# A change to a kernel

A Trainium2 kernel in raw Bass. Each change is traced through the code before it is run; then its result is given, and at the end why.

## The inputs

From the reference program:

~~~python
kernel_name = 'mk_seq_postln_d1_jaxref_r4_92fd38'
_drawn_inputs = setup_inputs
def setup_inputs(seed: int=0):
    np.random.seed(seed)
    _w = jnp.asarray
    def _L0_attn_setup():
        import jax, jax.numpy as jnp
        import numpy as np
        EMBED_DIM = 256
        PROJ_DIM = 64
        key = jax.random.key(seed)
        kx, kq, kk = jax.random.split(key, 3)
        x = jax.random.normal(kx, (8, 1024, EMBED_DIM), dtype=jnp.float32)
        scale = 1.0 / PROJ_DIM ** 0.5
        q_proj = jax.random.normal(kq, (EMBED_DIM, PROJ_DIM), dtype=jnp.float32) * scale
        k_proj = jax.random.normal(kk, (EMBED_DIM, PROJ_DIM), dtype=jnp.float32) * scale
        return {'x': x, 'q_proj': q_proj, 'k_proj': k_proj}
    _L0_attn_in = _L0_attn_setup()
    def _L0_ffn_setup():
        import jax, jax.numpy as jnp
        import numpy as np
        B, S, D, H, E, F, K = (2, 256, 256, 16, 8, 1024, 2)
        EPS = 1e-05
        def _layernorm(x, g, b):
            mu = jnp.mean(x, axis=-1, keepdims=True)
            var = jnp.mean(jnp.square(x - mu), axis=-1, keepdims=True)
            return (x - mu) * jax.lax.rsqrt(var + EPS) * g + b
        key = jax.random.key(seed)
        ks = jax.random.split(key, 12)
        w = lambda k, shape: jax.random.normal(k, shape, dtype=jnp.float32) * 0.02
        return {'x': jax.random.normal(ks[0], (B, S, D), dtype=jnp.float32), 'ln1_g': jnp.ones((D,), jnp.float32), 'ln1_b': jnp.zeros((D,), jnp.float32), 'ln2_g': jnp.ones((D,), jnp.float32), 'ln2_b': jnp.zeros((D,), jnp.float32), 'Wq': w(ks[1], (D, D)), 'Wk': w(ks[2], (D, D)), 'Wv': w(ks[3], (D, D)), 'Wo': w(ks[4], (D, D)), 'Wg': w(ks[5], (D, E)), 'W1': w(ks[6], (E, D, F)), 'b1': jnp.zeros((E, F), jnp.float32), 'W2': w(ks[7], (E, F, D)), 'b2': jnp.zeros((E, D), jnp.float32)}
    _L0_ffn_in = _L0_ffn_setup()
    _d = {'L0_attn_x': _L0_attn_in['x'], 'L0_attn_q_proj': _L0_attn_in['q_proj'], 'L0_attn_k_proj': _L0_attn_in['k_proj'], 'L0_ffn_ln1_g': _L0_ffn_in['ln1_g'], 'L0_ffn_ln1_b': _L0_ffn_in['ln1_b'], 'L0_ffn_ln2_g': _L0_ffn_in['ln2_g'], 'L0_ffn_ln2_b': _L0_ffn_in['ln2_b'], 'L0_ffn_Wq': _L0_ffn_in['Wq'], 'L0_ffn_Wk': _L0_ffn_in['Wk'], 'L0_ffn_Wv': _L0_ffn_in['Wv'], 'L0_ffn_Wo': _L0_ffn_in['Wo'], 'L0_ffn_Wg': _L0_ffn_in['Wg'], 'L0_ffn_W1': _L0_ffn_in['W1'], 'L0_ffn_b1': _L0_ffn_in['b1'], 'L0_ffn_W2': _L0_ffn_in['W2'], 'L0_ffn_b2': _L0_ffn_in['b2']}
    _x0 = _d['L0_attn_x']
    _d['L0_attn_x'] = jax.random.normal(jax.random.fold_in(jax.random.key(seed), 1), (1, 4096, 256), dtype=_x0.dtype)
    del _x0
    return _d
def setup_inputs(seed=0):
    import zlib
    import numpy as np
    out = dict(_drawn_inputs(seed))
    spreads = {'L0_ffn_ln1_g': (1.0, 0.6),
     'L0_ffn_ln1_b': (0.0, 0.8),
     'L0_ffn_ln2_g': (1.0, 0.6),
     'L0_ffn_ln2_b': (0.0, 0.409),
     'L0_ffn_b1': (0.0, 0.618),
     'L0_ffn_b2': (0.0, 0.1)}
    factors = {'L0_ffn_Wq': 8.0, 'L0_ffn_Wk': 8.0}
    for name, (base, spread) in spreads.items():
        noise = np.random.default_rng([zlib.crc32(name.encode()), seed]).standard_normal(out[name].shape)
        drawn = base * np.exp(spread * noise) if base else spread * noise
        out[name] = jnp.asarray(drawn.astype(out[name].dtype))
    for name, factor in factors.items():
        out[name] = (out[name] * factor).astype(out[name].dtype)
    return out
~~~

## The kernel

This version passes the check below. Parts that the changes do not touch are left out, as marked.

~~~python
import concourse.bass as bass
from concourse import mybir
from concourse.alu_op_type import AluOpType as ALU
from contextlib import ExitStack
F32 = mybir.dt.float32
F32R = mybir.dt.float32r
BF16 = mybir.dt.bfloat16
F16 = mybir.dt.float16
U32 = mybir.dt.uint32
I32 = mybir.dt.int32
ACT = mybir.ActivationFunctionType
AX = mybir.AxisListType
ds = bass.ds
P = 128
TOKENS, D = 4096, 256
HALVES = D // P
TILES = TOKENS // P
CHUNK = 512
CHUNKS = TOKENS // CHUNK
TPC = CHUNK // P
PROJ = 64
HEADS, DH = 16, 16
# ... lines 23 to 29 stand in the diff
PAIRS = TPC // 2
PARTS = 2
Q_PARTS = (0, 0, 1)
K_PARTS = (0, 1, 0)
SROWS = len(Q_PARTS) * DH
MROWS = 2
# ... lines 36 to 39 left out
SIDE = TOKENS // 2
# ... lines 41 to 54 left out
VISITS = ((0, 0, CHUNK),) + tuple((p, lo, lo + HALF) for p in range(1, 7) for lo in (0, HALF)) + ((7, 0, CHUNK),)
# ... lines 56 to 71 left out
    return max(n for n, (pair, lo, hi) in enumerate(VISITS) if pair == t // 2)
# ... lines 73 to 80 left out
class Chain:
    def __init__(self, eng, sem):
        self.eng, self.sem, self.base, self.n = eng, sem, 0, 0
    def enter(self, it, per):
        self.outer, self.per, self.before = self.base, per, self.n
        self.base, self.n = self.base + self.n + it * per, 0
    def leave(self, rounds):
        assert self.n == self.per, (self.n, self.per)
        self.base, self.n = self.outer, self.before + self.per * rounds
# ... lines 90 to 92 left out
    def wait(self):
        self.eng.wait_ge(self.sem, self.base + self.n)
def linear_attention(nc, dram, keep):
    with ExitStack() as ctx:
        def sb(name, shape, dt=F32):
            return ctx.enter_context(nc.sbuf_tensor(name, shape, dt))
        def ps(name, shape, dt=F32):
            return ctx.enter_context(nc.psum_tensor(name, shape, dt))
        def sem(name):
            return ctx.enter_context(nc.semaphore(name))
# ... lines 103 to 123 left out
        tr_ps = banks[:, 0:2, :]
# ... lines 125 to 155 left out
        def _(sp):
# ... lines 157 to 167 left out
            sp.sem_inc(parts_free, 2)
            stored = [0, 0]
            for it in range(CHUNKS // 2):
                for b in range(2):
# ... lines 172 to 194 left out
                    sp.sem_inc(parts_free, 1)
            sp.wait_ge(x1_out, 16 * CHUNKS)
        @block.gpsimd
        def _(pool):
# ... lines 199 to 201 left out
            nc.gpsimd.affine_select(out=ident[:, :], in_=ident[:, :], compare_op=ALU.not_equal, fill=1.0,
                                    base=0, pattern=[[-1, P]], channel_multiplier=1).then_inc(consts_set, 1)
            nc.gpsimd.memset(kv[:, D:D + 1], 1.0).then_inc(consts_set, 1)
            pool.dma_start(gain1[:, :], dram["ln1_g"].rearrange("(j p) -> p j", p=P), allow_slow_non_contiguous=True).then_inc(affine_in, 16)
            pool.dma_start(bias1[:, :], dram["ln1_b"].rearrange("(j p) -> p j", p=P), allow_slow_non_contiguous=True).then_inc(affine_in, 16)
            for c in range(CHUNKS):
                pool.wait_ge(hn_ready, c + 1)
                for t in range(TPC):
                    at = TPC * c + t
                    nc.gpsimd.tensor_scalar(x_all[:, at, :], x_all[:, at, :], mean_var[:, c % 2, t, 0:1],
                                            rstd[:, c % 2, 0, t:t + 1], ALU.subtract, ALU.mult).then_inc(x1_ready, 1)
        @block.tensor
        def _(pe):
            pe.sem_inc(x_in_free, 2)
# ... lines 216 to 224 left out
            def features(c, b, more):
# ... lines 226 to 242 left out
                pe.sem_inc(x_in_free, 1)
# ... lines 244 to 294 left out
        def _(act):
            act.preload_act_table(ACT.Exp)
            with act.Fori(0, CHUNKS // 2) as it:
                for b in range(2):
                    c = it * 2 + b
                    act.wait_ge(xT_in_psum, c + 1)
                    for j in range(HALVES):
                        nc.scalar.activation(xT[:, b, j, :], tr_ps[:, j, :], ACT.Copy).then_inc(xT_ready, 1)
                    act.wait_ge(feat_in_psum, c + 1)
                    nc.scalar.activation(k_feat[:, b, :, :], kf_ps, ACT.Exp).then_inc(feat_ready, 1)
                    nc.scalar.activation(q_feat[:, ds(c * CHUNK, CHUNK)], qf_ps, ACT.Exp).then_inc(feat_ready, 1)
# ... lines 306 to 343 left out
        def _(dve):
            ch = Chain(dve, dve_chain)
            dve.wait_ge(consts_set, 4)
            with dve.Fori(0, CHUNKS) as c:
                dve.wait_ge(kv_in_psum, c + 1)
                nc.vector.tensor_tensor(kv[:, 0:D], kv[:, 0:D], kv_ps, ALU.add).then_inc(kv_added, 1)
# ... lines 350 to 362 left out
            def variance(c):
# ... lines 364 to 373 left out
                nc.vector.tensor_scalar(std[:, 0, :], var, EPS, None, ALU.add).then_inc(var_ready, 1)
                nc.vector.tensor_scalar(std[:, 1, :], var, 1.0 + EPS, EPS * EPS, ALU.mult, ALU.add).then_inc(var_ready, 1)
# ... lines 376 to 408 left out
            for c in range(CHUNKS):
# ... lines 410 to 423 left out
                if c < DIFF_CHUNKS:
                    dve.wait_ge(high_ready, parts_before(c) + 5)
                    nc.vector.tensor_tensor(parts[:, c % 2, 4, 1, :].rearrange("p (j t) -> p j t", j=HALVES), k_diff[:, :, :],
                                            parts[:, c % 2, 4, 0, :].bitcast(F32).rearrange("p (j t) -> p j t", j=HALVES),
                                            ALU.subtract).then_inc(low_ready, 1)
def softmax_attention(nc, dram, keep):
    with ExitStack() as ctx:
        def sb(name, shape, dt=F32):
            return ctx.enter_context(nc.sbuf_tensor(name, shape, dt))
        def ps(name, shape, dt=F32):
            return ctx.enter_context(nc.psum_tensor(name, shape, dt))
        def sem(name):
            return ctx.enter_context(nc.semaphore(name))
# ... lines 437 to 468 left out
        def _(sp):
            def load_head(h, par):
                for side, at in ((0, 0), (1, TOP_ROW)):
                    for n, part in enumerate(K_PARTS):
                        sp.dma_start(k_ring[at + DH * n:at + DH * n + DH, ds(par, 1), :].bitcast(F32).rearrange("r a k -> r (a k)"),
                                     dram["ks"][part, ds(h * DH, DH), side, :]).then_inc(head_in, 16)
                for j, at in ((0, 0), (1, TOP_ROW)):
                    for n, part in enumerate(K_PARTS):
                        sp.dma_start(kd_ring[at + DH * n:at + DH * n + DH, ds(par, 1), :].bitcast(F32).rearrange("r a k -> r (a k)"),
                                     dram["kd"][part, ds(h * DH, DH), j, :]).then_inc(head_in, 16)
            def load_q(h, qc, buf):
                for at in (0, TOP_ROW):
                    for n, part in enumerate(Q_PARTS):
                        sp.dma_start(q_stage[at + DH * n:at + DH * n + DH, ds(buf * CHUNK, CHUNK)].bitcast(F32),
                                     dram["qs"][part, ds(h * DH, DH), ds(qc * CHUNK, CHUNK)]).then_inc(q_in, 16)
            def rows(n, buf):
# ... lines 485 to 496 left out
            def store(n, h, qc):
# ... lines 498 to 500 left out
                sp.dma_start(dram["z"][ds(h * CHUNKS + qc, 1), :], ctx_stage[DH:O_COLS, :]).then_inc(ctx_out, 16)
            sp.sem_inc(ctx_out, 2 * 16)
# ... lines 503 to 532 left out
        def _(pool):
# ... lines 534 to 539 left out
            pool.sem_inc(o_summed, 1)
            def copy_v(h, par):
                ch.inc(nc.gpsimd.tensor_copy(v_here[:, par, :, 0:DH], v_all[:, :, ds(h * DH, DH)]))
                ch.wait()
                pool.sem_inc(v_ready, 1)
            def split_max(n):
                pool.wait_ge(max_ready, n)
                pool.wait_ge(tile_max_done, n + 1)
                nc.gpsimd.tensor_tensor(neg_max[:, :], no_max[:, :], tile_max[:, :], ALU.subtract).then_inc(max_split, 1)
                nc.gpsimd.tensor_tensor(max_parts[:, 0, 0:TPC], no_max[:, :], tile_max[:, :], ALU.subtract).then_inc(max_split, 1)
# ... lines 550 to 552 left out
            def sum_o(n):
                pool.wait_ge(o_aligned, n * (16 * (P // SQ - 1)) + 16 * (P // SQ - 1))
                pool.wait_ge(ctx_out, n * (2 * 16) + 2 * 16)
                nc.gpsimd.tensor_tensor(ctx_stage[:, :], o_here[0:O_COLS, :], o_groups[:, 0, :], ALU.add).then_inc(o_added, 1)
                pool.wait_ge(o_added, n * 2 + 1)
                nc.gpsimd.tensor_tensor(ctx_stage[:, :], ctx_stage[:, :], o_groups[:, 1, :], ALU.add).then_inc(o_added, 1)
                pool.wait_ge(o_added, n * 2 + 2)
                nc.gpsimd.tensor_tensor(ctx_stage[:, :], ctx_stage[:, :], o_groups[:, 2, :], ALU.add).then_inc(o_summed, 1)
# ... lines 561 to 568 left out
            nc.gpsimd.tensor_tensor(neg_max[:, :], no_max[:, :], tile_max[:, :], ALU.subtract).then_inc(max_split, 1)
            nc.gpsimd.tensor_tensor(max_parts[:, 0, 0:TPC], no_max[:, :], tile_max[:, :], ALU.subtract).then_inc(max_split, 1)
# ... lines 571 to 576 left out
            with pool.Fori(0, HEADS // 2 - 1) as pair:
                ch.enter(pair, 2)
                for par in range(2):
                    h = pair * 2 + par
                    pool.wait_ge(pv_done, (h + 1) * (CHUNKS * len(VISITS)))
                    pool.sem_inc(pool_passed, 1)
# ... lines 583 to 595 left out
        def _(pe):
# ... lines 597 to 635 left out
            def values(i, visit):
                par = i // CHUNKS % 2
                pair, lo, hi = VISITS[visit]
# ... lines 639 to 762 left out
        def _(dve):
# ... lines 764 to 767 left out
            def plain(n, r):
                qt, j = PLAIN[r] // KCH, PLAIN[r] % KCH
                for k in range(2):
                    g = n * BLOCKS + plain_at(r) + k
                    dve.wait_ge(m_done, g + 1)
                    nc.vector.tensor_reduce(unit_max[:, n % 2, qt, 2 * j + k:2 * j + k + 1], m_ps[:, g % 3, :],
                                            AX.X, ALU.max).then_inc(m_read, 1)
            def partners(n, u):
                dve.wait_ge(s_read, diff_place(n, u) + 1)
                for k in range(2):
                    g, j = n * BLOCKS + PARTNER_AT[u] + k, 1 - k
                    dve.wait_ge(m_done, g + 1)
                    dve.sem_inc(dve_passed, 1)
                    nc.vector.tensor_tensor_reduce(excess[:, u, j, :], m_ps[:, g % 3, :], excess[:, u, j, :], 1.0, LEAST,
                                                   ALU.add, ALU.max, unit_max[:, n % 2, u, 2 * j:2 * j + 1]).then_inc(m_read, 1)
            def tile_maxima(n):
                dve.wait_ge(m_read, n * BLOCKS + BLOCKS)
                nc.vector.tensor_reduce(tile_max[:, :], unit_max[:, n % 2, :, :], AX.X, ALU.max).then_inc(tile_max_done, 1)
# ... lines 786 to 811 left out
def row_statistics(nc, dve, ch, stats, mean_var, std, rstd, var_ready, std_ready, n):
# ... lines 813 to 815 left out
    nc.vector.tensor_scalar(std[:, :], mean_var[:, :, 1], EPS, None, ALU.add).then_inc(var_ready, 1)
# ... lines 817 to 819 left out
def output_projection(nc, dram, keep):
    with ExitStack() as ctx:
        def sb(name, shape, dt=F32):
            return ctx.enter_context(nc.sbuf_tensor(name, shape, dt))
        def sem(name):
            return ctx.enter_context(nc.semaphore(name))
# ... lines 826 to 833 left out
        banks = ctx.enter_context(nc.psum_tensor("banks_o", [P, 8, CHUNK], F32))
# ... lines 835 to 886 left out
        def _(pool):
            for c in range(CHUNKS):
                pool.wait_ge(x2_ready, c + 1)
                own = slice(TPC * c, TPC * c + TPC)
                nc.gpsimd.tensor_tensor(x1[:, own, :], x1[:, own, :], x2[:, own, :], ALU.add).then_inc(x1_added, 1)
        @block.vector
        def _(dve):
# ... lines 894 to 904 left out
            for c in range(CHUNKS):
# ... lines 906 to 908 left out
                nc.vector.tensor_tensor(x2[:, TPC * c:TPC * c + TPC, :], att_ps[:, c % 2, :, :],
                                        x1[:, TPC * c:TPC * c + TPC, :], ALU.add).then_inc(x2_ready, 1)
# ... lines 911 to 913 left out
def routing(nc, dram, keep):
    with ExitStack() as ctx:
        def sb(name, shape, dt=F32):
            return ctx.enter_context(nc.sbuf_tensor(name, shape, dt))
        def sem(name):
            return ctx.enter_context(nc.semaphore(name))
# ... lines 920 to 926 left out
        mT = sb("mT", [P, 2, HALVES, CHUNK])
# ... lines 928 to 935 left out
        banks = ctx.enter_context(nc.psum_tensor("banks_r", [P, 6, CHUNK], F32))
        tr_ps = banks[:, 0:4, :].rearrange("p (b j) n -> p b j n", b=2)
        logit_ps = banks[:, 4:6, 0:TPC * EXPERTS]
# ... lines 939 to 941 left out
        logits_done, logits_kept, shifted_ready, exp_ready = (
            sem("logits_done"), sem("logits_kept"), sem("shifted_ready"), sem("exp_ready"))
        zeros_set, zeros_out = sem("zeros_set"), sem("zeros_out")
        dve_chain = sem("dve_chain_r")
        block = ctx.enter_context(nc.Block())
        @block.sync
# ... lines 948 to 957 stand in the diff
                           allow_slow_non_contiguous=True).then_inc(affine_in, 16)
            pool.dma_start(bias2[:, :], dram["ln2_b"].rearrange("(j p) -> p j", p=P),
                           allow_slow_non_contiguous=True).then_inc(affine_in, 16)
            nc.gpsimd.memset(zeros[:, :, :], 0.0).then_inc(zeros_set, 1)
            for c in range(CHUNKS):
                pool.wait_ge(hn_ready, c + 1)
# ... lines 964 to 1014 left out
        def _(dve):
            ch = Chain(dve, dve_chain)
            def do(ins):
                ch.inc(ins)
                ch.wait()
# ... lines 1020 to 1032 left out
            nc.vector.tensor_tensor(logits[:, :, :], logits[:, :, :], top_logit[:, :].unsqueeze(2).to_broadcast(wide),
                                    ALU.subtract).then_inc(shifted_ready, 1)
# ... lines 1035 to 1049 left out
def dispatch(nc, dram, keep):
    with ExitStack() as ctx:
        def sb(name, shape, dt=F32):
            return ctx.enter_context(nc.sbuf_tensor(name, shape, dt))
        def sem(name):
            return ctx.enter_context(nc.semaphore(name))
        hn, chosen_at, slot_of, tile_expert = keep["v_all"], keep["chosen_at"], keep["slot_of"], keep["tile_expert"]
        w1_in, w2_in = keep["w1_in"], keep["w2_in"]
        w1_high, w1_low, w2_high, w2_low = keep["w1_high"], keep["w1_low"], keep["w2_high"], keep["w2_low"]
        NT = SLOT_TILES + 1
        earlier = sb("earlier", [P, P])
        ones = sb("ones", [P, P])
        count_i = sb("count_i_d", [P, NT], I32)
        count = sb("count_d", [P, NT])
        picks = sb("picks", [P, TOP, TILES, EXPERTS])
        both = sb("both", [P, TILES, EXPERTS])
# ... lines 1066 to 1073 stand in the diff
        slot_f = sb("slot_f", [P, TOP, TILES])
        over = sb("over", [P, NT, EXPERTS])
        expert_f = sb("expert_f", [P, NT])
        counts_ps = ctx.enter_context(nc.psum_tensor("counts_ps", [P, 2, CHUNK], F32))
        within_ps = counts_ps[:, 0, 0:TILES * EXPERTS].rearrange("p (t e) -> p t e", e=EXPERTS)
        total_ps = counts_ps[:, 1, 0:TILES * EXPERTS].rearrange("p (t e) -> p t e", e=EXPERTS)
        consts_ready, both_ready, counted, slots_ready = (
            sem("consts_ready_d"), sem("both_ready"), sem("counted"), sem("slots_ready"))
        scattered = sem("scattered")
        dve_chain, w_in = sem("dve_chain_d"), sem("w_in")
        block = ctx.enter_context(nc.Block())
        @block.sync
# ... lines 1086 to 1094 stand in the diff
            nc.gpsimd.iota(count_i[:, :], [[1, NT]], base=0, channel_multiplier=0).then_inc(consts_ready, 1)
            nc.gpsimd.memset(ones[:, :], 1.0).then_inc(consts_ready, 1)
            pool.wait_ge(consts_ready, 2)
            nc.gpsimd.tensor_copy(count[:, :], count_i[:, :]).then_inc(consts_ready, 1)
            nc.gpsimd.affine_select(out=earlier[:, :], in_=ones[:, :], compare_op=ALU.is_gt, fill=0.0,
                                    base=0, pattern=[[1, P]], channel_multiplier=-1).then_inc(consts_ready, 1)
            pool.wait_ge(slots_ready, 1)
            for t in range(TILES):
                for n in range(TOP):
                    nc.gpsimd.indirect_dma_start(
                        dram["slots"], bass.IndirectOffsetOnAxis(slot_of[:, t, n:n + 1], 0), hn[:, t, :], None
                    ).then_inc(scattered, 16)
            pool.wait_ge(scattered, 16 * TOP * TILES)
# ... lines 1108 to 1116 left out
        def _(dve):
            ch = Chain(dve, dve_chain)
            def do(ins):
                ch.inc(ins)
                ch.wait()
            dve.wait_ge(consts_ready, 4)
            experts_row = count[:, 0:EXPERTS].unsqueeze(1)
            for n in range(TOP):
                do(nc.vector.tensor_tensor(picks[:, n, :, :], experts_row.to_broadcast([P, TILES, EXPERTS]),
                                           chosen_at[:, :, n].unsqueeze(2).to_broadcast([P, TILES, EXPERTS]),
                                           ALU.is_equal))
            nc.vector.tensor_tensor(both[:, :, :], picks[:, 0, :, :], picks[:, 1, :, :], ALU.add).then_inc(both_ready, 1)
            dve.wait_ge(counted, 2)
            ch.inc(nc.vector.tensor_scalar(totals[:, :, :], total_ps, 1.0, None, ALU.mult))
            do(nc.vector.tensor_scalar(sums[:, 0, :, :], total_ps, 1.0, None, ALU.mult))
            now, far = 0, 1
            while far < TILES:
                ch.inc(nc.vector.tensor_scalar(sums[:, 1 - now, 0:far, :], sums[:, now, 0:far, :], 1.0, None, ALU.mult))
                do(nc.vector.tensor_tensor(sums[:, 1 - now, far:TILES, :], sums[:, now, far:TILES, :],
                                           sums[:, now, 0:TILES - far, :], ALU.add))
# ... lines 1137 to 1154 stand in the diff
                do(nc.vector.tensor_tensor(picks[:, n, :, :], picks[:, n, :, :], rank[:, :, :], ALU.mult))
                do(nc.vector.tensor_reduce(slot_f[:, n, :], picks[:, n, :, :], AX.X, ALU.add))
                do(nc.vector.tensor_scalar(slot_of[:, :, n], slot_f[:, n, :], 1.0, None, ALU.mult))
            do(nc.vector.tensor_tensor(over[:, :, :], tile_end[:, :].unsqueeze(1).to_broadcast([P, NT, EXPERTS]),
                                       count[:, :].unsqueeze(2).to_broadcast([P, NT, EXPERTS]), ALU.is_le))
            do(nc.vector.tensor_reduce(expert_f[:, :], over[:, :, :], AX.X, ALU.add))
# ... lines 1161 to 1174 stand in the diff
        def sb(name, shape, dt=F32):
            return ctx.enter_context(nc.sbuf_tensor(name, shape, dt))
        def sem(name):
            return ctx.enter_context(nc.semaphore(name))
# ... lines 1179 to 1210 stand in the diff
        def per_tile(body):
            def run(eng):
                body(0, 0, True)
                with eng.Fori(0, (SLOT_TILES - 1) // 2) as it:
                    for n in range(2):
                        body(eng.snap(it * 2 + (n + 1)), (n + 1) % 2, False)
            return run
        assert SLOT_TILES % 2 == 1
        @block.sync
        def _(sp):
# ... lines 1221 to 1230 stand in the diff
                             ).then_inc(bias_full[b], 16)
                sp.dma_start(b2_here[:, b, :], dram["b2"][ds(e, 1), :].to_broadcast([P, D])).then_inc(bias_full[b], 16)
            def load(j, b, first):
                load_rows(j, b)
                if first:
                    return
# ... lines 1237 to 1254 stand in the diff
                           allow_slow_non_contiguous=True).then_inc(affine_in, 16)
            pool.dma_start(bias2[:, :], dram["ln2_b"].rearrange("(j p) -> p j", p=P),
                           allow_slow_non_contiguous=True).then_inc(affine_in, 16)
            nc.gpsimd.memset(zero[:, :], 0.0).then_inc(zero_set, 1)
# ... lines 1259 to 1291 stand in the diff
            pe.sem_inc(hidden_used, 4)
            pe.sem_inc(rows_used, 2)
# ... lines 1294 to 1300 stand in the diff
            def up(j, b, f):
                pe.wait_ge(low_done, j * FT + (f + 1))
                for half in range(HALVES):
                    for n, (w, m) in enumerate(((w1_high, m_high), (w1_high, m_low), (w1_low, m_high))):
                        last = nc.tensor.matmul(h_ps[:, f % 2, :], w[:, b, half, f, :], m[:, b, half, :],
                                                start=(half == 0 and n == 0), stop=(half == HALVES - 1 and n == 2))
                last.then_inc(h_done, 1)
# ... lines 1308 to 1323 stand in the diff
                    up(j, b, f)
                    if f >= 2:
                        down(j, b, f - 2)
                    elif not first:
                        down(j - 1, 1 - b, FT - 2 + f)
                    if f == 4:
                        turn(j + 1, 1 - b)
                pe.wait_ge(h_done, j * FT + FT)
                pe.sem_inc(ups_done, 1)
            turn(0, 0)
            per_tile(tile)(pe)
            for f in range(FT - 2, FT):
                down(SLOT_TILES - 1, (SLOT_TILES - 1) % 2, f)
        @block.scalar
# ... lines 1338 to 1344 stand in the diff
                for half in range(HALVES):
                    nc.scalar.activation(mT[:, half, :], tr_ps[:, half, :], ACT.Identity, bias=bias2[:, half:half + 1],
                                         scale=gain2[:, half:half + 1]).then_inc(mT_ready, 1)
# ... lines 1348 to 1355 stand in the diff
                for f in range(FT):
                    act.wait_ge(h_done, j * FT + (f + 1))
                    nc.scalar.activation(h_ps[:, f % 2, :], h_ps[:, f % 2, :], ACT.Gelu_apprx_tanh,
                                         bias=b1_here[:, b, f:f + 1]).then_inc(h_read, 1)
                    act.wait_ge(h_read, j * FT + (f + 1))
                    act.wait_ge(hidden_used, j * FT + (f + 1))
                    nc.scalar.activation(hidden_high[:, f % 4, :], h_ps[:, f % 2, :], ACT.Copy).then_inc(high_done, 1)
                    if f == 4 and not first:
# ... lines 1364 to 1367 left out
                    if f == FT - 1 and not first:
                        act.wait_ge(stored, j * 16)
                        act.sem_inc(y_free, 1)
            split_rows(0, 0)
            per_tile(tile)(act)
            store(SLOT_TILES - 1)
            act.wait_ge(stored, SLOT_TILES * 16)
        @block.vector
        def _(dve):
            def low_rows(j, b):
                dve.wait_ge(m_high_ready, j + 1)
                nc.vector.tensor_tensor(m_low[:, b, :, :], mT[:, :, :], m_high[:, b, :, :].bitcast(F32), ALU.subtract
                                        ).then_inc(m_ready, 1)
# ... lines 1381 to 1400 stand in the diff
def combine(nc, dram, keep):
    with ExitStack() as ctx:
        def sb(name, shape, dt=F32):
            return ctx.enter_context(nc.sbuf_tensor(name, shape, dt))
        def sem(name):
            return ctx.enter_context(nc.semaphore(name))
        acc, slot_of, share = keep["x_all"], keep["slot_of"], keep["chosen_share"]
        gathered = sb("gathered", [P, 2, TPC, TOP, D])
        sum_here = sb("sum_here", [P, 2, TPC, D])
# ... lines 1410 to 1437 left out
        def _(dve):
# ... lines 1439 to 1451 left out
            for c in range(CHUNKS):
                b = c % 2
                dve.wait_ge(rows_in[b], (c // 2 + 1) * (16 * TPC * TOP))
# ... lines 1455 to 1471 left out
                nc.vector.tensor_scalar(std[:, b, :], mean_var[:, :, 1], EPS, None, ALU.add).then_inc(var_ready, 1)
# ... lines 1473 to 1480 left out
def program(nc, dram):
    def left(stack, name, shape, dt=F32):
        return stack.enter_context(nc.sbuf_tensor(name, shape, dt))
    def right(stack, name, shape, dt=F32):
        return stack.enter_context(nc.sbuf_tensor(name, shape, dt, side="right"))
    with ExitStack() as whole:
        keep = {
# ... lines 1488 to 1493 left out
            "chosen_share": left(whole, "chosen_share", [P, TILES, TOP]),
            "slot_of": left(whole, "slot_of", [P, TILES, TOP], U32),
            "tile_expert": left(whole, "tile_expert", [P, SLOT_TILES + 1], U32),
        }
        with ExitStack() as through_routing:
            keep["v_all"] = right(through_routing, "v_all", [P, TILES, D])
            with ExitStack() as first:
                keep["x_all"] = left(first, "x_all", [P, TILES, D])
                linear_attention(nc, dram, keep)
            softmax_attention(nc, dram, keep)
# ... lines 1504 to 1511 stand in the diff
                keep[name] = left(whole, name, [P, 2, FT, D], F32R)
            dispatch(nc, dram, keep)
        experts(nc, dram, keep)
        combine(nc, dram, keep)
_INS = ["x", "q_proj", "k_proj", "ln1_g", "ln1_b", "ln2_g", "ln2_b", "Wq", "Wk", "Wv", "Wo", "Wg", "W1", "b1", "W2", "b2"]
_OF = {"x": "L0_attn_x", "q_proj": "L0_attn_q_proj", "k_proj": "L0_attn_k_proj"}
def kernel(**inputs):
# ... lines 1519 to 1522 left out
    arrays, dram = {}, {}
    for name in _INS:
        a = np.ascontiguousarray(inputs[_OF.get(name, "L0_ffn_" + name)])
        arrays["in_" + name] = a
        dram[name] = nc.dram_tensor("in_" + name, a.shape, F32, kind="ExternalInput").ap()
    dram["qs"] = nc.dram_tensor("qs_dram", (PARTS, D, TOKENS), F32).ap()
    dram["ks"] = nc.dram_tensor("ks_dram", (PARTS, D, 2, SIDE), F32).ap()
    dram["kd"] = nc.dram_tensor("kd_dram", (PARTS, D, 2, KD_COLS), F32).ap()
    dram["ctx"] = nc.dram_tensor("ctx_dram", (CHUNKS, HEADS, DH, CHUNK), F32).ap()
# ... lines 1532 to 1539 stand in the diff
    return r.results[0]["out_0"]
~~~

## The check

Each version is built for the chip and then run in the instruction-level simulator with its race detector on. The run must end, and the outputs must be finite and agree with the reference within bounds. A version can fail by a data race, a semaphore race, a deadlock, NaN or inf, wrong values, a read of memory that it has not written, or a refusal by the build. The simulator fills memory that was never written with NaN and refuses most reads of bytes that still belong to an earlier tile. The race detector takes semaphore waits and drains, with what follows from them, as order. Queue order serves between TensorE's matmuls and transposes, except in the row-tile case below; on another engine it does not order a compute instruction's write after an earlier compute instruction's read, whatever the distance. It also counts as data races, when nothing orders them, two engines on one PSUM bank and 32-partition quadrant, reads included; two matmuls from different row tiles of one tiling mode into one bank and quadrant; and two Pool instructions in which different Q7 cores both read or both write the same 16 partitions, the cores being counted from each operand's start partition. A wait on an engine's compute instruction covers its earlier compute instructions. Most reads of SBUF or PSUM bytes last written under another tensor's name are refused, padding included.

## Change 1, to the kernel above

~~~diff
--- before.py
+++ after.py
@@ -23,7 +23,10 @@
 EXPERTS, FF = 8, 1024
 FT = FF // P
 TOP = 2
-SLOT_TILES = (TOP * TOKENS + EXPERTS * (CHUNK - 1)) // CHUNK
+ROWS_E = 256
+TPE = ROWS_E // P
+SLOT_TILES = (TOP * TOKENS + EXPERTS * (ROWS_E - 1)) // ROWS_E
+MOST_TILES = TOKENS // ROWS_E
 EPS = 1e-5
 Z_EPS = 1e-8
 QK_BANKS = 3
@@ -948,10 +951,10 @@
         def _(sp):
             sp.dma_start(w_g[:, :, :], dram["Wg"].rearrange("(j p) e -> p j e", p=P)).then_inc(router_in, 16)
             sp.wait_ge(zeros_set, 1)
-            with sp.Fori(0, SLOT_TILES + 1) as j:
+            with sp.Fori(0, (SLOT_TILES + 1) * ROWS_E // CHUNK) as j:
                 sp.dma_start(dram["slots"][ds(j * CHUNK, CHUNK), :].rearrange("(t p) d -> p t d", p=P), zeros[:, :, :]
                              ).then_inc(zeros_out, 16)
-            sp.wait_ge(zeros_out, 16 * (SLOT_TILES + 1))
+            sp.wait_ge(zeros_out, 16 * ((SLOT_TILES + 1) * ROWS_E // CHUNK))
         @block.gpsimd
         def _(pool):
             pool.dma_start(gain2[:, :], dram["ln2_g"].rearrange("(j p) -> p j", p=P),
@@ -1066,8 +1069,9 @@
         totals = sb("totals", [P, TILES, EXPERTS])
         sums = sb("sums", [P, 2, TILES, EXPERTS])
         rank = sb("rank", [P, TILES, EXPERTS])
-        starts = sb("starts", [P, EXPERTS])
+        starts = sb("starts", [P, MOST_TILES])
         table = sb("table", [P, EXPERTS, EXPERTS])
+        reached = sb("reached", [P, EXPERTS, MOST_TILES])
         tiles_of = sb("tiles_of", [P, EXPERTS])
         tile_end = sb("tile_end", [P, EXPERTS])
         base = sb("base", [P, EXPERTS])
@@ -1086,9 +1090,9 @@
         def _(sp):
             sp.wait_ge(slots_ready, 1)
             e = sp.value_load(tile_expert[0:1, 0:1], min_val=0, max_val=EXPERTS - 1)
-            sp.dma_start(w1_in[:, :, :], dram["W1"][ds(e, 1), :, :].rearrange("a (j p) f -> p (a j) f", p=P)
+            sp.dma_start(w1_in[:, 0, :, :], dram["W1"][ds(e, 1), :, :].rearrange("a (j p) f -> p (a j) f", p=P)
                          ).then_inc(w_in, 16)
-            sp.dma_start(w2_in[:, :, :], dram["W2"][ds(e, 1), :, :].rearrange("a (p t) d -> (a p) t d", t=FT)
+            sp.dma_start(w2_in[:, 0, :, :], dram["W2"][ds(e, 1), :, :].rearrange("a (p t) d -> (a p) t d", t=FT)
                          ).then_inc(w_in, 16)
         @block.gpsimd
         def _(pool):
@@ -1137,18 +1141,18 @@
                 now, far = 1 - now, far * 2
             do(nc.vector.tensor_tensor(rank[:, :, :], sums[:, now, :, :], totals[:, :, :], ALU.subtract))
             do(nc.vector.tensor_tensor(rank[:, :, :], rank[:, :, :], within_ps, ALU.add))
-            do(nc.vector.tensor_scalar(starts[:, :], count[:, 0:EXPERTS], float(CHUNK), None, ALU.mult))
-            square = [P, EXPERTS, EXPERTS]
-            do(nc.vector.tensor_tensor(table[:, :, :], sums[:, now, TILES - 1, :].unsqueeze(2).to_broadcast(square),
-                                       starts[:, :].unsqueeze(1).to_broadcast(square), ALU.is_gt))
-            do(nc.vector.tensor_reduce(tiles_of[:, :], table[:, :, :], AX.X, ALU.add))
+            do(nc.vector.tensor_scalar(starts[:, :], count[:, 0:MOST_TILES], float(ROWS_E), None, ALU.mult))
+            square, oblong = [P, EXPERTS, EXPERTS], [P, EXPERTS, MOST_TILES]
+            do(nc.vector.tensor_tensor(reached[:, :, :], sums[:, now, TILES - 1, :].unsqueeze(2).to_broadcast(oblong),
+                                       starts[:, :].unsqueeze(1).to_broadcast(oblong), ALU.is_gt))
+            do(nc.vector.tensor_reduce(tiles_of[:, :], reached[:, :, :], AX.X, ALU.add))
             do(nc.vector.tensor_tensor(table[:, :, :], experts_row.to_broadcast(square),
                                        count[:, 0:EXPERTS].unsqueeze(2).to_broadcast(square), ALU.is_le))
             do(nc.vector.tensor_tensor(table[:, :, :], table[:, :, :], tiles_of[:, :].unsqueeze(1).to_broadcast(square),
                                        ALU.mult))
             do(nc.vector.tensor_reduce(tile_end[:, :], table[:, :, :], AX.X, ALU.add))
             do(nc.vector.tensor_tensor(base[:, :], tile_end[:, :], tiles_of[:, :], ALU.subtract))
-            do(nc.vector.tensor_scalar(base[:, :], base[:, :], float(CHUNK), None, ALU.mult))
+            do(nc.vector.tensor_scalar(base[:, :], base[:, :], float(ROWS_E), None, ALU.mult))
             do(nc.vector.tensor_tensor(rank[:, :, :], rank[:, :, :],
                                        base[:, :].unsqueeze(1).to_broadcast([P, TILES, EXPERTS]), ALU.add))
             for n in range(TOP):
@@ -1161,14 +1165,14 @@
             do(nc.vector.tensor_scalar(tile_expert[:, :], expert_f[:, :], float(EXPERTS - 1), None, ALU.min))
             dve.sem_inc(slots_ready, 1)
             dve.wait_ge(w_in, 32)
-            w1 = w1_in[:, :, :].rearrange("p j (i t) -> p j t i", t=FT)
+            w1 = w1_in[:, 0, :, :].rearrange("p j (i t) -> p j t i", t=FT)
             for half in range(HALVES):
                 ch.inc(nc.vector.tensor_scalar(w1_high[:, 0, half, :, :], w1[:, half, :, :], 1.0, None, ALU.mult))
-            do(nc.vector.tensor_scalar(w2_high[:, 0, :, :], w2_in[:, :, :], 1.0, None, ALU.mult))
+            do(nc.vector.tensor_scalar(w2_high[:, 0, :, :], w2_in[:, 0, :, :], 1.0, None, ALU.mult))
             for half in range(HALVES):
                 ch.inc(nc.vector.tensor_tensor(w1_low[:, 0, half, :, :], w1[:, half, :, :],
                                                w1_high[:, 0, half, :, :].bitcast(F32), ALU.subtract))
-            do(nc.vector.tensor_tensor(w2_low[:, 0, :, :], w2_in[:, :, :], w2_high[:, 0, :, :].bitcast(F32),
+            do(nc.vector.tensor_tensor(w2_low[:, 0, :, :], w2_in[:, 0, :, :], w2_high[:, 0, :, :].bitcast(F32),
                                        ALU.subtract))
 def experts(nc, dram, keep):
     with ExitStack() as ctx:
@@ -1179,32 +1183,32 @@
         ident, tile_expert = keep["ident"], keep["tile_expert"]
         gain2 = sb("gain2_e", [P, HALVES])
         bias2 = sb("bias2_e", [P, HALVES])
-        rows = sb("rows_e", [P, 2, TPC, D])
-        mT = sb("mT_e", [P, HALVES, CHUNK])
-        m_high = sb("m_high", [P, 2, HALVES, CHUNK], F32R)
-        m_low = sb("m_low", [P, 2, HALVES, CHUNK], F32R)
+        rows = sb("rows_e", [P, 2, TPE, D])
+        mT = sb("mT_e", [P, HALVES, ROWS_E])
+        m_high = sb("m_high", [P, 2, HALVES, ROWS_E], F32R)
+        m_low = sb("m_low", [P, 2, HALVES, ROWS_E], F32R)
         w1_in, w2_in = keep["w1_in"], keep["w2_in"]
         w1_high, w1_low, w2_high, w2_low = keep["w1_high"], keep["w1_low"], keep["w2_high"], keep["w2_low"]
         b1_here = sb("b1_here", [P, 2, FT])
         b2_here = sb("b2_here", [P, 2, D])
         zero = sb("zero", [P, 1])
-        hidden_high = sb("hidden_high", [P, 4, CHUNK], F32R)
-        hidden_low = sb("hidden_low", [P, 4, CHUNK], F32R)
-        y_out = sb("y_out", [P, TPC, D])
-        h_ps = ctx.enter_context(nc.psum_tensor("h_ps", [P, 2, CHUNK], F32))
-        y_ps = ctx.enter_context(nc.psum_tensor("y_ps", [P, 2, 2, CHUNK], F32))
-        tr_ps = ctx.enter_context(nc.psum_tensor("tr_ps", [P, 2, CHUNK], F32))
+        hidden_high = sb("hidden_high", [P, 4, ROWS_E], F32R)
+        hidden_low = sb("hidden_low", [P, 4, ROWS_E], F32R)
+        y_out = sb("y_out", [P, TPE, D])
+        h_banks = ctx.enter_context(nc.psum_tensor("h_ps", [P, 2, CHUNK], F32))
+        h_ps = h_banks[:, :, 0:ROWS_E]
+        y_ps = ctx.enter_context(nc.psum_tensor("y_ps", [P, 2, TPE * D], F32))
+        tr_ps = ctx.enter_context(nc.psum_tensor("tr_ps", [P, HALVES, ROWS_E], F32))
         affine_in, zero_set = sem("affine_in_e"), sem("zero_set")
         rows_full, bias_full = [sem("rows_full0"), sem("rows_full1")], [sem("bias_full0"), sem("bias_full1")]
         rows_used, turned, mT_ready, m_high_ready, m_ready = (
             sem("rows_used"), sem("turned_e"), sem("mT_ready_e"), sem("m_high_ready_e"), sem("m_ready"))
-        w1_full, w2_full, w1_split, w2_split, w_ready = (
-            sem("w1_full"), sem("w2_full"), sem("w1_split"), sem("w2_split"), sem("w_ready"))
+        w1_full, w2_full, w1_split, w2_split = sem("w1_full"), sem("w2_full"), sem("w1_split"), sem("w2_split")
+        w1_rounded, w2_rounded, w1_ready, w2_ready = sem("w1_rounded"), sem("w2_rounded"), sem("w1_ready"), sem("w2_ready")
         sync_passed, pool_passed = sem("sync_passed_e"), sem("pool_passed_e")
         h_done, h_read, high_done, low_done, hidden_used = (
             sem("h_done"), sem("h_read"), sem("high_done"), sem("low_done_e"), sem("hidden_used"))
         ups_done, y_read, stored, y_free = sem("ups_done"), sem("y_read"), sem("stored_e"), sem("y_free")
-        W_OPS = 6
         block = ctx.enter_context(nc.Block())
         def nth(j, b):
             return (j + (2 - b)) * 8
@@ -1221,10 +1225,10 @@
             def load_rows(j, b):
                 sp.wait_ge(rows_used, j + 1)
                 sp.sem_inc(sync_passed, 1)
-                sp.dma_start(rows[:, b, :, :], dram["slots"][ds(j * CHUNK, CHUNK), :].rearrange("(t p) d -> p t d", p=P)
+                sp.dma_start(rows[:, b, :, :], dram["slots"][ds(j * ROWS_E, ROWS_E), :].rearrange("(t p) d -> p t d", p=P)
                              ).then_inc(rows_full[b], 16)
             def load_bias(j, b):
-                sp.wait_ge(y_read, j * 2 + 2)
+                sp.wait_ge(y_read, j + 1)
                 sp.sem_inc(sync_passed, 1)
                 e = sp.value_load(tile_expert[0:1, ds(j, 1)], min_val=0, max_val=EXPERTS - 1)
                 sp.dma_start(b1_here[:, b, :], dram["b1"][ds(e, 1), :].rearrange("a (p t) -> (a p) t", t=FT)
@@ -1237,18 +1241,16 @@
                 e = sp.value_load(tile_expert[0:1, ds(j, 1)], min_val=0, max_val=EXPERTS - 1)
                 sp.wait_ge(w1_split, j)
                 sp.sem_inc(sync_passed, 1)
-                sp.dma_start(w1_in[:, :, :], dram["W1"][ds(e, 1), :, :].rearrange("a (j p) f -> p (a j) f", p=P)
+                sp.dma_start(w1_in[:, b, :, :], dram["W1"][ds(e, 1), :, :].rearrange("a (j p) f -> p (a j) f", p=P)
                              ).then_inc(w1_full, 16)
                 load_bias(j - 1, 1 - b)
                 sp.wait_ge(w2_split, j)
                 sp.sem_inc(sync_passed, 1)
                 e = sp.value_load(tile_expert[0:1, ds(j, 1)], min_val=0, max_val=EXPERTS - 1)
-                sp.dma_start(w2_in[:, :, :], dram["W2"][ds(e, 1), :, :].rearrange("a (p t) d -> (a p) t d", t=FT)
+                sp.dma_start(w2_in[:, b, :, :], dram["W2"][ds(e, 1), :, :].rearrange("a (p t) d -> (a p) t d", t=FT)
                              ).then_inc(w2_full, 16)
             per_tile(load)(sp)
-            sp.wait_ge(w1_split, SLOT_TILES)
-            load_bias(SLOT_TILES - 1, (SLOT_TILES - 1) % 2)
-            load_rows(SLOT_TILES, SLOT_TILES % 2)
+            load(sp.snap(SLOT_TILES), SLOT_TILES % 2, False)
         @block.gpsimd
         def _(pool):
             pool.dma_start(gain2[:, :], dram["ln2_g"].rearrange("(j p) -> p j", p=P),
@@ -1259,33 +1261,22 @@
             pool.wait_ge(zero_set, 1)
             def split(j, b, first):
                 if first:
-                    pool.sem_inc(w_ready, W_OPS)
-                    pool.sem_inc(w1_split, 1)
-                    pool.sem_inc(w2_split, 1)
                     return
                 pool.wait_ge(ups_done, j + 1)
                 pool.wait_ge(w1_full, j * 16)
-                w1 = w1_in[:, :, :].rearrange("p j (i t) -> p j t i", t=FT)
+                w1 = w1_in[:, b, :, :].rearrange("p j (i t) -> p j t i", t=FT)
                 for half in range(HALVES):
                     nc.gpsimd.tensor_tensor(w1_high[:, b, half, :, :], w1[:, half, :, :],
                                             zero[:, :].unsqueeze(2).to_broadcast([P, FT, P]), ALU.add
-                                            ).then_inc(w_ready, 1)
-                pool.wait_ge(w_ready, j * W_OPS + 2)
-                for half in range(HALVES):
-                    nc.gpsimd.tensor_tensor(w1_low[:, b, half, :, :], w1[:, half, :, :],
-                                            w1_high[:, b, half, :, :].bitcast(F32), ALU.subtract).then_inc(w_ready, 1)
-                pool.wait_ge(w_ready, j * W_OPS + 4)
-                pool.sem_inc(w1_split, 1)
+                                            ).then_inc(w1_rounded, 1)
                 pool.wait_ge(hidden_used, j * FT + (4 - FT))
                 pool.wait_ge(w2_full, j * 16)
-                nc.gpsimd.tensor_tensor(w2_high[:, b, :, :], w2_in[:, :, :],
-                                        zero[:, :].unsqueeze(2).to_broadcast([P, FT, D]), ALU.add).then_inc(w_ready, 1)
-                pool.wait_ge(w_ready, j * W_OPS + 5)
-                nc.gpsimd.tensor_tensor(w2_low[:, b, :, :], w2_in[:, :, :], w2_high[:, b, :, :].bitcast(F32),
-                                        ALU.subtract).then_inc(w_ready, 1)
-                pool.wait_ge(w_ready, j * W_OPS + 6)
-                pool.sem_inc(w2_split, 1)
+                for lo in (0, FT // 2):
+                    nc.gpsimd.tensor_tensor(w2_high[:, b, lo:lo + FT // 2, :], w2_in[:, b, lo:lo + FT // 2, :],
+                                            zero[:, :].unsqueeze(2).to_broadcast([P, FT // 2, D]), ALU.add
+                                            ).then_inc(w2_rounded, 1)
             per_tile(split)(pool)
+            split(pool.snap(SLOT_TILES), SLOT_TILES % 2, False)
         @block.tensor
         def _(pe):
             pe.sem_inc(ups_done, 2)
@@ -1294,7 +1285,7 @@
             def turn(j, b):
                 pe.wait_ge(rows_full[b], nth(j, b))
                 for half in range(HALVES):
-                    for t in range(TPC):
+                    for t in range(TPE):
                         last = nc.tensor.transpose(tr_ps[:, half, P * t:P * t + P], rows[:, b, t, P * half:P * half + P],
                                                    ident[:, :])
                 last.then_inc(turned, 1)
@@ -1308,16 +1299,18 @@
             def down(j, b, f):
                 pe.wait_ge(low_done, j * FT + (f + 3))
                 if f == 0:
-                    pe.wait_ge(y_read, j * 2 + 2)
-                for t in range(TPC):
+                    pe.wait_ge(y_read, j + 1)
+                if f % (FT // 2) == 0:
+                    pe.wait_ge(w2_ready, j * 2 + (2 * f // FT + 1))
+                for t in range(TPE):
                     cols = slice(P * t, P * t + P)
                     for n, (h, w) in enumerate(((hidden_high, w2_high), (hidden_high, w2_low), (hidden_low, w2_high))):
-                        last = nc.tensor.matmul(y_ps[:, b, t // 2, D * (t % 2):D * (t % 2) + D], h[:, f % 4, cols],
-                                                w[:, b, f, :], start=(f == 0 and n == 0 and t % 2 == 0),
+                        last = nc.tensor.matmul(y_ps[:, b, D * t:D * t + D], h[:, f % 4, cols],
+                                                w[:, b, f, :], start=(f == 0 and n == 0 and t == 0),
                                                 stop=(f == FT - 1 and n == 2), skip_group_check=True)
                 last.then_inc(hidden_used, 1)
             def tile(j, b, first):
-                pe.wait_ge(w_ready, j * W_OPS + 6)
+                pe.wait_ge(w1_ready, j * 2 + 2)
                 pe.wait_ge(m_ready, j + 1)
                 pe.sem_inc(rows_used, 1)
                 for f in range(FT):
@@ -1338,7 +1331,7 @@
         def _(act):
             act.preload_act_table(ACT.Gelu_apprx_tanh)
             act.sem_inc(low_done, 2)
-            act.sem_inc(y_read, 4)
+            act.sem_inc(y_read, 2)
             act.wait_ge(affine_in, 2 * 16)
             def split_rows(j, b):
                 act.wait_ge(turned, j + 1)
@@ -1348,8 +1341,8 @@
                 act.wait_ge(mT_ready, j * 2 + 2)
                 nc.scalar.activation(m_high[:, b, :, :], mT[:, :, :], ACT.Copy).then_inc(m_high_ready, 1)
             def store(j):
-                act.wait_ge(y_read, j * 2 + 6)
-                act.dma_start(dram["y_slots"][ds(j * CHUNK, CHUNK), :].rearrange("(t p) d -> p t d", p=P), y_out[:, :, :]
+                act.wait_ge(y_read, j + 3)
+                act.dma_start(dram["y_slots"][ds(j * ROWS_E, ROWS_E), :].rearrange("(t p) d -> p t d", p=P), y_out[:, :, :]
                               ).then_inc(stored, 16)
             def tile(j, b, first):
                 act.wait_ge(bias_full[b], nth(j, b) * 2)
@@ -1381,20 +1374,47 @@
             def add_b2(j, b):
                 dve.wait_ge(hidden_used, j * FT + (FT + 4))
                 dve.wait_ge(y_free, j + 1)
-                for n in range(2):
-                    nc.vector.tensor_tensor(y_out[:, 2 * n:2 * n + 2, :], y_ps[:, b, n, :].rearrange("p (t d) -> p t d", t=2),
-                                            b2_here[:, b, :].unsqueeze(1).to_broadcast([P, 2, D]), ALU.add
-                                            ).then_inc(y_read, 1)
+                nc.vector.tensor_tensor(y_out[:, :, :], y_ps[:, b, :].rearrange("p (t d) -> p t d", t=TPE),
+                                        b2_here[:, b, :].unsqueeze(1).to_broadcast([P, TPE, D]), ALU.add
+                                        ).then_inc(y_read, 1)
+            def low_w1(j, b, half):
+                dve.wait_ge(w1_rounded, j * 2 + (half - 1))
+                w1 = w1_in[:, b, half, :].rearrange("p (i t) -> p t i", t=FT)
+                nc.vector.tensor_tensor(w1_low[:, b, half, :, :], w1, w1_high[:, b, half, :, :].bitcast(F32),
+                                        ALU.subtract).then_inc(w1_ready, 1)
+                if half == HALVES - 1:
+                    dve.wait_ge(w1_ready, j * 2 + 2)
+                    dve.sem_inc(w1_split, 1)
+            def low_w2(j, b, part):
+                dve.wait_ge(w2_rounded, j * 2 + (part - 1))
+                some = slice(FT // 2 * part, FT // 2 * part + FT // 2)
+                nc.vector.tensor_tensor(w2_low[:, b, some, :], w2_in[:, b, some, :], w2_high[:, b, some, :].bitcast(F32),
+                                        ALU.subtract).then_inc(w2_ready, 1)
+                if part == 1:
+                    dve.wait_ge(w2_ready, j * 2 + 2)
+                    dve.sem_inc(w2_split, 1)
             def tile(j, b, first):
                 for f in range(FT):
-                    if f == 3 and not first:
+                    if f == 2 and not first:
                         add_b2(j - 1, 1 - b)
                     dve.wait_ge(high_done, j * FT + (f + 1))
                     nc.vector.tensor_tensor(hidden_low[:, f % 4, :], h_ps[:, f % 2, :],
                                             hidden_high[:, f % 4, :].bitcast(F32), ALU.subtract).then_inc(low_done, 1)
+                    if f == 3:
+                        low_w1(j + 1, 1 - b, 0)
+                    if f == 4:
+                        low_w1(j + 1, 1 - b, 1)
+                    if f == 5:
+                        low_w2(j + 1, 1 - b, 0)
                     if f == 6:
                         low_rows(j + 1, 1 - b)
+                    if f == 7:
+                        low_w2(j + 1, 1 - b, 1)
             dve.sem_inc(y_free, 1)
+            dve.sem_inc(w1_ready, 2)
+            dve.sem_inc(w2_ready, 2)
+            dve.sem_inc(w1_split, 2)
+            dve.sem_inc(w2_split, 2)
             low_rows(0, 0)
             per_tile(tile)(dve)
             add_b2(SLOT_TILES - 1, (SLOT_TILES - 1) % 2)
@@ -1504,8 +1524,8 @@
             keep["x_all"] = left(whole, "x1_back", [P, TILES, D])
             output_projection(nc, dram, keep)
             routing(nc, dram, keep)
-            keep["w1_in"] = left(whole, "w1_in", [P, HALVES, FF])
-            keep["w2_in"] = left(whole, "w2_in", [P, FT, D])
+            keep["w1_in"] = left(whole, "w1_in", [P, 2, HALVES, FF])
+            keep["w2_in"] = left(whole, "w2_in", [P, 2, FT, D])
             for name in ("w1_high", "w1_low"):
                 keep[name] = left(whole, name, [P, 2, HALVES, FT, P], F32R)
             for name in ("w2_high", "w2_low"):
@@ -1532,8 +1552,8 @@
     dram["z"] = nc.dram_tensor("z_dram", (HEADS * CHUNKS, CHUNK), F32).ap()
     dram["maxima"] = nc.dram_tensor("maxima_dram", (P, MROWS, SQ), F32).ap()
     dram["x1"] = nc.dram_tensor("x1_dram", (P, TILES, D), F32).ap()
-    dram["slots"] = nc.dram_tensor("slots_dram", ((SLOT_TILES + 1) * CHUNK, D), F32).ap()
-    dram["y_slots"] = nc.dram_tensor("y_slots_dram", (SLOT_TILES * CHUNK, D), F32).ap()
+    dram["slots"] = nc.dram_tensor("slots_dram", ((SLOT_TILES + 1) * ROWS_E, D), F32).ap()
+    dram["y_slots"] = nc.dram_tensor("y_slots_dram", (SLOT_TILES * ROWS_E, D), F32).ap()
     dram["out"] = nc.dram_tensor("out_0", (1, TOKENS, D), F32, kind="ExternalOutput").ap()
     program(nc, dram)
     r = run(nc, [arrays], core_ids=[0])
~~~

### Trace

1. Hunks in order.
- Constants: `ROWS_E = 256`, `TPE`, `SLOT_TILES`, `MOST_TILES`.
- `routing`: trip count of the zero fill and its wait on `zeros_out`.
- `dispatch`: `starts` widened, new `reached`, the multiplier `ROWS_E`, slot 0 of the doubled `w1_in`/`w2_in`.
- `experts` buffers: `rows`, `mT`, `m_high`, `m_low`, `hidden_*`, `y_out`, PSUM `h_banks`, `y_ps`, `tr_ps`; `w_ready` replaced by `w1_rounded`, `w2_rounded`, `w1_ready`, `w2_ready`.
- Sync: W loads go to slot `b`; the tail becomes `load(SLOT_TILES)`.
- Pool: low parts and seed increments removed, tail split added.
- PE: `down` waits on `w2_ready`, `tile` on `w1_ready`.
- ACT: `y_read` counts and `store`.
- DVE: one-piece `add_b2`, new `low_w1`, `low_w2`, seeds.
- `program` and `kernel`: `w1_in`, `w2_in`, `slots` and `y_slots` sizes.

2. Counts. (8192 + 8*255) // 256 = 10232 // 256 = 39, which is odd, so the assert holds. `slots` has 40*256 = 10240 rows, and the zero fill makes 40*256/512 = 20 trips of 512, all of it; the wait is 320. `per_tile` runs 0, then 1..38 over 19 trips. `tile_expert` has 40 entries, so index 39 is inside. This hunk is consistent.

3. Tile counting in `dispatch`. An expert holds at most 4096 rows, so 16 starts (0..3840) suffice. `count` has NT = 40 columns, so `count[:, 0:16]` is written. `reached` is written by the comparison before its reduce, with `do` waiting between. `table` is next written before it is read. This closes.

4. PSUM. `h_banks` takes two banks and `h_ps` uses 1 KiB of each. `y_ps` takes 2*512 fp32, one bank per `b`. `tr_ps` is 2*256 fp32, one bank. In `down`, `start` is true only for f = 0, n = 0, t = 0, the first matmul in that bank; t = 1 finds clear bits and overwrites, which is the idiom the Trainium skill's PSUM page describes for disjoint columns. Does the clear hit an unread result? `down(j,b,0)` waits `y_read >= j+1`; with a seed of 2 that means tiles up to j-2 were read. Closed by that wait.

5. `add_b2` at f == 2. Tile j waits `hidden_used >= (j-1)*8+12 = 8j+4`; the seed is 4, so 8j downs. The last two are issued by PE in tile j at f = 0 and 1, and need `low_done` of tile j-1 only. No cycle. `store(j-1)` waits `y_read >= j+2`, equal to seed 2 plus j. `y_free >= j` at tile j has seed 1 plus j-1 increments. Consistent.

6. W1 rounding and low part. Pool gives `w1_rounded` 2j-1 and 2j for tile j; `low_w1` waits `2j + half - 1`, the same numbers. `w1_ready` has seed 2 and reaches 2j+2; PE waits 2j+2 and passes at j = 0 by the seed, with slot 0 filled in `dispatch`. Overwriting `w1_high[b]` is guarded by `ups_done >= j+1`, meaning tiles up to j-2. The W1 side is ordered after the load has arrived.

7. W2. `down` waits 2j+1 at f = 0 and 2j+2 at f = 4, matching `low_w2` parts 0 and 1. Pool's `hidden_used >= 8j-4` means 8(j-1) downs, tiles up to j-2. Overwrite closed.

8. Last trip. `load(39,1)` needs `rows_used >= 40`: 2 + 38 is reached when tile 37 starts. `w1_split >= 39` needs 37 splits, done in tile 36. `split(39)` needs `ups_done >= 40`, tile 37. `turn(39,1)` waits `rows_full[1] >= 320`, twenty loads of 16. No deadlock appears.

9. Reuse of `w1_in[b]`. Sync's load j waits `w1_split >= j`. The seed is now 2, so j-2 splits are complete; the DVE wait `w1_ready >= 2j+2` before each increment covers the reads, and `w1_rounded` covers the Pool ones. The bytes are safe: slot b is free when it is loaded.

10. Does `w1_full` still count one load at a time? Formerly the seed was 1, so load j+1 waited for split j-1+1 = j, which itself had waited `w1_full >= 16j`; load j had landed before load j+1 was issued. The new seed of 2 removes that. Start with load 1: `w1_split >= 1` passes at once, and the DMA goes to slot 1 with 16 increments on `w1_full`. `load_bias(0,0)` waits `y_read >= 1`, seeded; `w2_split >= 1` is seeded. Then load 2: `rows_used >= 3` needs PE to enter tile 0, which waits only `w1_ready >= 2` (seed) and `m_ready >= 1`. `w1_split >= 2` is the seed. So the W1 load of tile 2 can be issued while that of tile 1 is in flight.

11. Who waits there? Pool's `split(1,1)` does `wait_ge(w1_full, 16)`. Increments of both loads can make up the 16. Does something else order them? The loads' prerequisites are the `rows_used`, `y_read` and split counts just listed; none depends on `w1_full >= 16`. For general j, load j+1 needs split j-1 and PE entering tile j-1, and neither needs load j. So no chain closes it on a middle trip (j = 20) either.

12. Does issue on one queue serve? The Trainium skill's DMA page says completion is not FIFO per issuing engine, and that two DMAs in flight on one semaphore let a wait pass before the earlier one has fully landed; it asks for one semaphore per in-flight slot. `rows_full` and `bias_full` are pairs indexed by `b`, while `w1_full` and `w2_full` are single names although their buffers became two deep.

13. `w2_full` has the same shape: `w2_split` is seeded 2, and load 2 of W2 waits `w2_split >= 2` (seed) and `load_bias(1)`'s `y_read >= 2` (seed). `wait_ge(w2_full, 16)` in `split(1)` can be met by both.

14. Weighing. Arithmetic, banks, trip counts and buffer reuse hold. The fault is in the order, not in timing luck: the missing edge exists on every schedule, so a detector of semaphore races should report it at the first trips, on `w1_full`. A data race on `w1_in[:, 1]` would follow from the same wait, but the ambiguous wait itself is the first thing expected. `sp.snap` on a plain integer cannot be judged from the printed lines. The forecast is a semaphore race.

Verdict before the run: it fails with a semaphore race (chance of passing: 7 in 100).

### Result

The version failed with a semaphore race.

~~~text
SemaphoreRace: SP (I-42906) increments semaphore 202:w1_full from 16 to 32 and is not ordered after Pool (I-43023)'s wait for it >= 16, which can be met by SP (I-42834) (incremented it to 16) and also by this update: on hardware the wait may pass after either.
~~~

## Trying a fix

Steps 10 to 13 found it. SP (I-42834), the load of tile 1, raises 202:w1_full to 16; SP (I-42906), tile 2's load, raises it to 32, unordered after Pool (I-43023)'s wait for 16. `w2_full` has the same slip. Each slot needs its own semaphore.

~~~diff
--- before.py
+++ after.py
@@ -1204,5 +1204,6 @@
         rows_used, turned, mT_ready, m_high_ready, m_ready = (
             sem("rows_used"), sem("turned_e"), sem("mT_ready_e"), sem("m_high_ready_e"), sem("m_ready"))
-        w1_full, w2_full, w1_split, w2_split = sem("w1_full"), sem("w2_full"), sem("w1_split"), sem("w2_split")
+        w1_full, w2_full = [sem("w1_full0"), sem("w1_full1")], [sem("w2_full0"), sem("w2_full1")]
+        w1_split, w2_split = sem("w1_split"), sem("w2_split")
         w1_rounded, w2_rounded, w1_ready, w2_ready = sem("w1_rounded"), sem("w2_rounded"), sem("w1_ready"), sem("w2_ready")
         sync_passed, pool_passed = sem("sync_passed_e"), sem("pool_passed_e")
@@ -1243,5 +1244,5 @@
                 sp.sem_inc(sync_passed, 1)
                 sp.dma_start(w1_in[:, b, :, :], dram["W1"][ds(e, 1), :, :].rearrange("a (j p) f -> p (a j) f", p=P)
-                             ).then_inc(w1_full, 16)
+                             ).then_inc(w1_full[b], 16)
                 load_bias(j - 1, 1 - b)
                 sp.wait_ge(w2_split, j)
@@ -1249,5 +1250,5 @@
                 e = sp.value_load(tile_expert[0:1, ds(j, 1)], min_val=0, max_val=EXPERTS - 1)
                 sp.dma_start(w2_in[:, b, :, :], dram["W2"][ds(e, 1), :, :].rearrange("a (p t) d -> (a p) t d", t=FT)
-                             ).then_inc(w2_full, 16)
+                             ).then_inc(w2_full[b], 16)
             per_tile(load)(sp)
             load(sp.snap(SLOT_TILES), SLOT_TILES % 2, False)
@@ -1264,5 +1265,5 @@
                     return
                 pool.wait_ge(ups_done, j + 1)
-                pool.wait_ge(w1_full, j * 16)
+                pool.wait_ge(w1_full[b], (j + b) * 8)
                 w1 = w1_in[:, b, :, :].rearrange("p j (i t) -> p j t i", t=FT)
                 for half in range(HALVES):
@@ -1271,5 +1272,5 @@
                                             ).then_inc(w1_rounded, 1)
                 pool.wait_ge(hidden_used, j * FT + (4 - FT))
-                pool.wait_ge(w2_full, j * 16)
+                pool.wait_ge(w2_full[b], (j + b) * 8)
                 for lo in (0, FT // 2):
                     nc.gpsimd.tensor_tensor(w2_high[:, b, lo:lo + FT // 2, :], w2_in[:, b, lo:lo + FT // 2, :],
~~~

Load j+2 on a slot waits for `w1_split` or `w2_split` at j+2, hence for split j and Pool's wait before it. The count `(j + b) * 8` gives 16 for tiles 1 and 2 and 32 for tiles 3 and 4, since tile 0 comes from `dispatch`. `nth` would ask one load too many of slot 0. Two more semaphores are needed, and a race hidden behind this one is the main risk; a pass is likely. Chance of passing: 89 in 100.

The patched version passed the check.

The run confirms that the patch cures the fault: with one semaphore per slot, the next increments on it after load j's are load j + 2's, which the split waits already put after Pool's wait for load j. The patch adds no order between the loads, and two loads may still be in flight. The `w2_full` half stays right by the code but unproven alone, since the failing run reported only `w1_full` and no run tested that half by itself. The patched version was not run on a chip.

## Why change 1 failed

The message names the missing order: the increments of tile 2's load on `w1_full` are not ordered after Pool's wait for 16. By steps 10 and 11 they are not ordered after the increments of tile 1's load either, so they can help to meet that wait. The Trainium skill's DMA page describes this: two DMAs in flight on one semaphore can let a wait pass before the earlier one has fully landed, and it asks for one semaphore per in-flight slot.

Before the change, the seed of 1 from `pool.sem_inc(w1_split, 1)` held load 2 back until split 1 had finished, after its own `w1_full` wait.

The hazard is real on trn2: that page reports stale partitions observed there, in one test program with this pattern.

The trace in hindsight. The forecast was right, by the true cause. Steps 10 to 12 decided it. The last sentence of step 6 is false: Pool's only wait for the arrival is the one on `w1_full`, which steps 10 and 11 show can pass before the load of that tile has landed, so the W1 rounding was not ordered after it. Step 9's waits put the reads of a slot before the next load into it. Recounted: 39 tiles, 20 zero-fill trips, `rows_full[1] >= 320`, and j - 1 splits before load j + 1 all hold. Step 13's second fault, on `w2_full`, is real by the code though the message names only `w1_full`; the patched version removes it with `w2_full[b]`. Step 14's doubt over `sp.snap(SLOT_TILES)` is settled: the patched version keeps that line, builds and passes.

To carry over. When a change lets a second DMA start before the wait for the first has passed, as a second buffer with a higher release seed does, check whether the second's increments on a shared semaphore are ordered after that wait or after the first's increments. If they are ordered after neither, restore such an order or give each buffer slot its own semaphore, with each reload of a slot ordered after the wait for its previous load.
